# A change to a kernel

A Trainium2 kernel in Tile. Each change is traced through the code before it is run; then its result is given, and at the end why.

## The inputs

From the reference program:

~~~python
kernel_name = 'mk_recurrent_d1_jaxref_r4_d0d26a'
~~~

The reference program's inputs, by name, type and shape:

~~~text
L0_attn_x: float32 [16, 512, 256]
L0_attn_v_w: float32 [256, 256]
L0_attn_v_b: float32 [256]
L0_attn_out_w: float32 [256, 256]
L0_attn_out_b: float32 [256]
L0_attn_qmod_w: float32 [256, 16]
L0_attn_qmod_b: float32 [16]
L0_attn_kmod_w: float32 [256, 16]
L0_attn_kmod_b: float32 [16]
L0_attn_gate_w: float32 [256, 256]
L0_attn_gate_b: float32 [256]
L0_attn_mod_w: float32 [256, 128]
L0_attn_mod_b: float32 [128]
L0_attn_mod_basis: float32 [8, 16, 16]
L0_attn_freqs: float32 [16, 16, 8, 2]
L0_attn_amps: float32 [16, 16, 8]
L0_attn_phases: float32 [16, 16, 8]
L0_attn_cq_w: float32 [256, 128]
L0_attn_ck_w: float32 [256, 128]
L0_attn_ffn_w1: float32 [256, 1024]
L0_attn_ffn_b1: float32 [1024]
L0_attn_ffn_w2: float32 [1024, 256]
L0_attn_ffn_b2: float32 [256]
L0_attn_ln1_g: float32 [256]
L0_attn_ln1_b: float32 [256]
L0_attn_ln2_g: float32 [256]
L0_attn_ln2_b: float32 [256]
L0_ffn_w_gate: float32 [704, 256]
L0_ffn_w_up: float32 [704, 256]
L0_ffn_w_down: float32 [256, 704]
~~~

## The kernel

This version passes the check below. Parts that the changes do not touch are left out, as marked.

~~~python
import itertools
import math
from contextlib import ExitStack
import numpy as np
import concourse.bass as bass
import concourse.tile as tile
from concourse import mybir
from concourse.masks import make_identity
from concourse._compat import with_exitstack
F32 = mybir.dt.float32
I32 = mybir.dt.int32
F32R = mybir.dt.float32r
BF16 = mybir.dt.bfloat16
AF = mybir.ActivationFunctionType
ALU = mybir.AluOpType
AX = mybir.AxisListType
PSUM = bass.MemoryType.PSUM
DRAM = bass.MemoryType.DRAM
B, S, D = 16, 512, 256
H, M, W, R = 16, 16, 8, 8
HD = D // H
I_FF = 704
D_FF = 4 * D
ALPHA, MIX, STEP_A = 3.0, 0.15, 6.0
P = 128
NT = S // P
NC = D // P
CR = 8
SLOT = 32
VS = HD + 1
KS = 4 * CR + 4
KM = KS + 2
RV = 640
NEG = -1.0e30
LN_EPS = 1e-5
ROUND = 12582912.0
TURN = 6.283185
LEVEL = 6291456.0
EXPONENT = 0x7F800000
UNDER = 1.0 + 2.0**-22
@with_exitstack
def tile_block(ctx: ExitStack, tc: tile.TileContext, a: dict, pos: bass.AP, win: bass.AP, out: bass.AP):
    nc = tc.nc
    in_order = mybir.DependencyInfo(mybir.DependencyClass.NoSync, mybir.DependencyReason.DATA)
    class InOrder:
        def __init__(self, engine, fixed):
            self.engine, self.fixed, self.last = engine, fixed, None
        def follow(self, i):
            if self.fixed:
                if self.last is not None:
                    tc.add_manual_dep(i.ins, self.last.name, in_order, reason="order of an engine")
                self.last = i.ins
            return i
        def __getattr__(self, name):
            op = getattr(self.engine, name)
            return lambda *args, **kw: self.follow(op(*args, **kw))
    pe, dve, act = InOrder(nc.tensor, True), InOrder(nc.vector, False), InOrder(nc.scalar, False)
    def row_to_partitions(pool, src, n, name, eng=None):
        t = pool.tile([P, n], F32, name=name, tag=name)
        (eng or nc.sync).dma_start(out=t, in_=src.partition_broadcast(P))
        return t
    keep = ctx.enter_context(tc.tile_pool(name="keep", bufs=1))
    dram = ctx.enter_context(tc.tile_pool(name="scratch", bufs=1, space=DRAM))
    of_rows = keep.tile([P, B, 2, NT], F32, name="of_rows", tag="of_rows")
    rstd = [of_rows[:, b, 0, :] for b in range(B)]
    nmr = [of_rows[:, b, 1, :] for b in range(B)]
    ident = keep.tile([P, P], F32, name="ident", tag="ident")
    make_identity(nc, ident)
    mhalf = keep.tile([P, NT], F32, name="mhalf", tag="mhalf")
    nc.gpsimd.memset(mhalf, -0.5)
    rv = dram.tile([B, H, RV], F32, name="rv", tag="rv")
    sb = ctx.enter_context(tc.tile_pool(name="sb", bufs=1))
    ps_s = ctx.enter_context(tc.tile_pool(name="ps_s", bufs=1, space=PSUM))
    ps_c = ctx.enter_context(tc.tile_pool(name="ps_c", bufs=1, space=PSUM))
    ps = ctx.enter_context(tc.tile_pool(name="ps", bufs=5, space=PSUM))
    def load_x(b, t=None, by=nc.sync):
        if t is None:
            t = sb.tile([P, NT, D], F32, name=f"x_{b}", tag="x", bufs=2)
        by.dma_start(out=t, in_=a["x"][b].rearrange("(t p) d -> p t d", p=P))
        return t
    def statistics(mv, src):
        st = sb.tile([P, nc.vector.BN_STATS_DIM], F32, name="st", tag="st", bufs=2)
        dve.bn_stats(st, src)
        dve.bn_aggr(mv, st)
    def inverse_deviation(rs, var):
        nc.gpsimd.tensor_scalar(rs, var, LN_EPS, None, ALU.add)
        nc.gpsimd.tensor_tensor(rs, rs, mhalf[:, : rs.shape[1]], ALU.pow)
    def row_sums(b):
        return sb.tile([P, NT, 2], F32, name=f"mvx_{b}", tag="mvx", bufs=3)
    def statistics_of(b, x):
        mv = row_sums(b)
        for t in range(NT):
            statistics(mv[:, t, :], x[:, t, :])
        inverse_deviation(rstd[b], mv[:, :, 1])
        nc.gpsimd.tensor_scalar(nmr[b], mv[:, :, 0], -1.0, None, ALU.mult)
        nc.gpsimd.tensor_tensor(nmr[b], nmr[b], rstd[b], ALU.mult)
    def statistics_by_passes(b, x, junk):
        mv = row_sums(b)
# ... lines 99 to 108 left out
        nc.gpsimd.tensor_tensor(rstd[b], rstd[b], mhalf, ALU.pow)
        nc.gpsimd.tensor_tensor(nmr[b], mv[:, :, 0], rstd[b], ALU.mult)
        yield
    def layernorm(src, mean, rs, gain, bias):
        dve.scalar_tensor_tensor(src, src, mean, gain, ALU.subtract, ALU.mult)
        dve.scalar_tensor_tensor(src, src, rs, bias, ALU.mult, ALU.add)
    x_first = load_x(0)
    FR = 2 * 32 + H
    pos_sb = sb.tile([FR, S], F32, name="pos_sb", tag="ct0")
    fr = sb.tile([FR, M * W], F32, name="fr", tag="xqT")
    fr2 = sb.tile([H, M * W, 2], F32, name="fr2", tag="sl", bufs=2)
    dve.memset(pos_sb, 0.0)
    dve.memset(fr, 0.0)
    nc.sync.dma_start(out=fr2, in_=a["freqs"].rearrange("h m w c -> h (m w) c"))
    nc.sync.dma_start(out=fr[64:FR, :], in_=a["phases"].rearrange("h m w -> h (m w)"))
    for c in range(3):
        nc.sync.dma_start(out=pos_sb[32 * c : 32 * c + H, :], in_=pos[c].partition_broadcast(H))
    wq = keep.tile([P, NC, P], F32, name="wq", tag="wq")
    wk = keep.tile([P, NC, P], F32, name="wk", tag="wk")
    wm = keep.tile([P, NC, 2 * H], F32, name="wm", tag="wm")
    m_bias = keep.tile([P, 1], F32, name="m_bias", tag="m_bias")
    wv = keep.tile([P, NC, D], F32, name="wv", tag="wv")
    wo = keep.tile([P, NC, D], F32, name="wo", tag="wo")
    for w, name in ((wq, "cq_w"), (wk, "ck_w")):
        nc.scalar.dma_start(out=w, in_=a[name].rearrange("(c p) n -> p c n", p=P))
    for at, name in ((0, "qmod"), (H, "kmod")):
# ... lines 135 to 139 left out
    NF = D_FF // P
    w1 = keep.tile([P, NC, D_FF], F32, name="w1", tag="w1")
    w2 = keep.tile([P, NF, D], F32, name="w2", tag="w2")
    fb1 = keep.tile([P, NF], F32, name="fb1", tag="fb1")
    sums = keep.tile([P, P], F32R, name="sums", tag="sums")
    rows = keep.tile([P, 3, D], F32R, name="rows", tag="rows")
    NI = (I_FF + P - 1) // P
    wide = [keep.tile([P, NI * P], F32, name=f"wide{i}", tag=f"wide{i}") for i in range(2)]
    for t in wide:
        nc.gpsimd.memset(t[:, I_FF:], 0.0)
    wgT = keep.tile([P, NC, I_FF], F32, name="wgT", tag="wgT")
    wuT = keep.tile([P, NC, I_FF], F32, name="wuT", tag="wuT")
    wdT = keep.tile([P, NI, D], F32, name="wdT", tag="wdT")
    v_aug = [keep.tile([P, NT, H, VS], F32, name=f"va{i}", tag=f"va{i}") for i in range(2)]
    def fp4_stages(dst, src, n, width, eng=dve):
        nb = width // 16
        widest = 2 * D if width <= 2 * D else I_FF
        def temporary(name, columns):
            return sb.tile([P, widest // columns], F32, name=f"{name}{widest}", tag=f"{name}{widest}")[
                :n, : width // columns
            ]
        amax, scale, inv = (temporary(x, 16) for x in ("amax", "scale", "inv"))
        def blocks(t):
            return t.rearrange("p (n k) -> p n k", k=16)
        def per_block(t):
            return t.unsqueeze(2).to_broadcast([n, nb, 16])
        dve.tensor_reduce(amax, blocks(src), AX.X, ALU.max, apply_absolute_value=True)
        dve.tensor_scalar(inv, amax, UNDER / 6.0, UNDER * 1e-12, ALU.mult, ALU.max)
        dve.reciprocal(inv, inv)
        nc.gpsimd.tensor_tensor(blocks(dst), blocks(src), per_block(inv), ALU.mult)
        nc.gpsimd.tensor_scalar(scale, amax, 1.0 / 6.0, 1e-12, ALU.mult, ALU.max)
        yield
        m = sb.tile([P, I_FF], F32, name="m", tag="m")[:n, :width]
        dve.tensor_scalar(m.bitcast(I32), dst.bitcast(I32), EXPONENT, None, ALU.bitwise_and)
        dve.tensor_scalar(m, m, 1.0, LEVEL, ALU.max, ALU.mult)
        yield
        eng.tensor_tensor(dst, dst, m, ALU.add)
        yield
        eng.tensor_tensor(dst, dst, m, ALU.subtract)
        nc.gpsimd.tensor_tensor(blocks(dst), blocks(dst), per_block(scale), ALU.mult)
    def fp4(dst, src, n, width):
        for _ in fp4_stages(dst, src, n, width):
            pass
    def bank(name):
        return ps.tile([P, 512], F32, name=name, tag="mm")
    mm = pe.matmul
    def turn(dst, src, one=ident):
        pe.transpose(dst, src, one)
    mask = sb.tile([P, S], F32, name="mask", tag="mask")
    nc.gpsimd.memset(mask, 0.0)
    nc.gpsimd.affine_select(
        out=mask[:, S - P :], in_=mask[:, S - P :], pattern=[[-1, P]], compare_op=ALU.is_ge, fill=NEG,
        base=P - 1, channel_multiplier=-1,
    )
    q_d = [dram.tile([H, KS, S], F32, name=f"q_d{i}", tag=f"q_d{i}") for i in range(2)]
    k_d = [dram.tile([H, KM, S], F32, name=f"k_d{i}", tag=f"k_d{i}") for i in range(2)]
    units = sb.tile([2 * H, S], F32, name="units", tag="ct1")
    dve.memset(units, 1.0)
    own = 4 * CR
    for i in range(2):
        for image, at in ((q_d[i], own + 2), (k_d[i], own), (k_d[i], own + 4)):
            nc.sync.dma_start(out=image[:, at : at + 2, :], in_=units)
    cp = ps_c.tile([P, S], F32, name="cp", tag="cp")
    xns, vas, gates = {}, {}, {}
    later = []
    def caught_up():
        while later:
            later.pop(0)()
    BURSTS = (
        ((0, 0, 0),), ((1, 0, 0),), ((0, 1, 0), (0, 3, 384)), ((1, 1, 0), (1, 3, 384)), ((0, 2, 0), (1, 2, 256))
    )
    def biased(acc, i, lhs, rhs):
        mm(acc, sums, rows[:, i, :], start=True, stop=False)
        for c in range(len(lhs)):
            mm(acc, lhs[c], rhs[c], start=False, stop=(c == len(lhs) - 1))
    def rows_of(tiles, t):
        return tiles[t // 2][:, t % 2, :]
    def project(b, x):
        xns[b] = []
        for pair in range(2):
            xns[b].append(sb.tile([P, 2, D], F32, name=f"xn_{b}_{pair}", tag="xn", bufs=6))
# ... lines 221 to 225 left out
        xnT = sb.tile([P, NC, S], F32, name=f"xnT_{b}", tag="xnT")
# ... lines 227 to 235 left out
        def halves(name, tag):
            return tuple(
                sb.tile([P, S], F32R, name=f"{name}_{half}_{b}", tag=t, bufs=n)
                for half, t, n in (("hi", "hi", 2), ("lo", tag, 2 if tag == "lo" else 1))
            )
        def split(acc, hi, lo, flip, scale, bias, places):
            step = slice(None, None, -1) if flip else slice(None)
            if bias is None:
                act.activation(hi[:, step], acc, AF.Copy, scale=scale)
                op, by = ALU.mult, scale
            else:
                act.activation(hi[:, step], acc, AF.Identity, bias=bias)
                op, by = ALU.add, bias
            def rest():
                dve.scalar_tensor_tensor(lo[:, step], acc, by, hi[:, step].bitcast(F32), op, ALU.subtract)
                for half, to in zip((hi, lo), places):
                    for place in to:
                        nc.sync.dma_start(out=place, in_=half.bitcast(F32))
            later.append(rest)
# ... lines 255 to 258 left out
            def rest():
                dve.scalar_tensor_tensor(
                    lo[:, step], acc[:, :P], m_bias, hi[:, step].bitcast(F32), ALU.add, ALU.subtract
                )
                for t in range(NT):
                    to = (NT - 1 - t if flip else t) * P
                    nc.sync.dma_start(
                        out=image[:, at : at + 2, to : to + P],
                        in_=both[2 * H * t + p0 : 2 * H * t + p0 + H, :, :].bitcast(F32),
                    )
            later.append(rest)
        def projected(w, n):
            acc = bank(f"qk_{b}_{w.name}")
            for c in range(NC):
                mm(acc[:n], w[:, c, :], xnT[:, c, :], start=(c == 0), stop=(c == NC - 1))
            return acc
        qi, ki = q_d[b % 2], k_d[b % 2]
        def content(image, *which):
            return [image[:, CR * i : CR * (i + 1), :] for i in which]
# ... lines 278 to 290 left out
        ml = sb.tile([P, 4, P], F32R, name=f"ml_{b}", tag="lo", bufs=2)
        for i, p0, image, at, flip in ((0, 0, qi, own, True), (2, H, ki, own + 2, False)):
# ... lines 293 to 303 left out
    def operands(b, g):
        qs, ks = [], []
        for pair in range(2):
            qT = sb.tile([P, S], F32R, name=f"qT_{b}_{g}_{pair}", tag="qT", bufs=4)
            kT = sb.tile([P, S], F32R, name=f"kT_{b}_{g}_{pair}", tag="kT", bufs=4)
            for i in range(2):
                h = 4 * g + 2 * pair + i
                nc.sync.dma_start(out=qT[64 * i : 64 * i + KS, :].bitcast(F32), in_=q_d[b % 2][h])
                nc.sync.dma_start(out=kT[64 * i : 64 * i + KM, :].bitcast(F32), in_=k_d[b % 2][h])
            qs.append(qT)
            ks.append(kT)
        mx = sb.tile([P, 4, NT], F32, name=f"mx_{b}_{g}", tag="mx", bufs=2)
        return qs, ks, mx
    def scores(acc, burst, stationary, moving, rows_):
        for pair, block, at in burst:
            n = S - block * P
            for i in range(2):
                p0 = 64 * i
                mm(
                    acc[i][:, at : at + n],
                    stationary[pair][p0 : p0 + rows_, block * P : (block + 1) * P],
                    moving[pair][p0 : p0 + rows_, :n],
                    start=True,
                    stop=True,
                    skip_group_check=True,
                )
    def maxima(b, g, ops, k):
        qs, ks, mx = ops
        acc = [bank(f"ms_{b}_{g}_{k}_{i}") for i in range(2)]
        scores(acc, BURSTS[k], qs, ks, KS)
        for i in range(2):
            for pair, t, at in BURSTS[k]:
                n = S - t * P
                junk = sb.tile([P, S], BF16, name=f"junk_{b}_{g}_{pair}_{i}_{t}", tag="junk")
                dve.tensor_tensor_reduce(
                    junk[:, :n], acc[i][:, at : at + n], mask[:, S - n :], 1.0, -3.0e38, ALU.add, ALU.max,
                    mx[:, 2 * pair + i, t : t + 1],
                )
    def subtracted(b, g, ops):
        qs, ks, mx = ops
        n = 4 * NT
        mp = bank(f"mp_{b}_{g}")
        turn(mp[:n, :P], mx.rearrange("p h t -> p (h t)"))
        hi = sb.tile([n, P], F32R, name=f"mhi_{b}_{g}", tag="mhi")
        lo = sb.tile([n, P], F32R, name=f"mlo_{b}_{g}", tag="mlo")
        act.activation(hi, mp[:n, :P], AF.Copy, scale=-1.0)
        dve.scalar_tensor_tensor(lo, mp[:n, :P], -1.0, hi.bitcast(F32), ALU.mult, ALU.subtract)
        for pair in range(2):
            for i, half in enumerate((hi, lo)):
                nc.sync.dma_start(
                    out=qs[pair][KS + i :: 64, :].bitcast(F32).rearrange("h (t p) -> h t p", p=P),
                    in_=half[2 * pair * NT : 2 * (pair + 1) * NT, :].bitcast(F32),
                )
    def table_of(b, g):
        table = sb.tile([P, 4, S], F32, name=f"table_{b}_{g}", tag="table", bufs=2)
        line = rv[b, 4 * g, :]
        nc.sync.dma_start(out=table, in_=bass.AP(line.tensor, line.offset, [[1, P], [RV, 4], [1, S]]))
        return table
    def weights(b, g, ops, where, k):
        qs, ks, mx = ops
        burst = BURSTS[k]
        pairs = sorted({pair for pair, _, _ in burst})
        width = sum(S - j * P for pair, j, _ in burst if pair == pairs[0])
        first = (0, 0, 2, 2, 4)[k]
        if pairs[0] == 0:
            where[NT + first] = sb.tile(
                [P, 4, width], F32, name=f"pr_{b}_{g}_{first}", tag=f"pr{first // 2}", bufs=2 if first == 0 else 1
            )
        pr = where[NT + first]
        acc = ps_s.tile([P, 2, S], F32, name=f"ws_{b}_{g}_{k}", tag="ws")
        scores([acc[:, i, :] for i in range(2)], burst, ks, qs, KM)
        mine = slice(2 * pairs[0], 2 * pairs[-1] + 2)
        act.activation(
            pr[:, mine, :].rearrange("p (r i) n -> p r i n", i=2),
            acc[:, :, : width * len(pairs)].rearrange("p i (r n) -> p r i n", n=width),
            AF.Exp,
        )
        for pair, j, at in burst:
            if pair == pairs[0]:
                where[j] = pr[:, :, at : at + S - j * P]
    def tabled(where, table, k):
        heads = {pair for pair, _, _ in BURSTS[k]}
        mine = slice(2 * min(heads), 2 * max(heads) + 2)
        for j in sorted({j for _, j, _ in BURSTS[k]}):
            part = where[j][:, mine, :]
            nc.gpsimd.tensor_tensor(part, part, table[:, mine, j * P :], ALU.mult)
    def context(b, g, where):
        for j in range(NT):
            n = S - j * P
            for i in range(4):
                mm(
                    cp[SLOT * i : SLOT * i + VS, :n],
                    vas[b][:, j, 4 * g + i, :],
                    where[j][:, i, :],
                    start=(j == 0),
                    stop=(j == NT - 1),
                    skip_group_check=True,
                )
    def kept(b, g):
        ct = sb.tile([P, S], F32, name=f"ct_{b}_{g}", tag=f"ct{g}")
        act.copy(ct[:, ::-1], cp)
        cts.append(ct)
    def output(b, h, cts, half, mv):
        cTs = {}
        def normal(t):
            tp = bank(f"ctp_{b}_{t}").rearrange("p (h s) -> p h s", s=SLOT)
            for g in range(H // 4):
                turn(tp[:, 4 * g : 4 * g + 4, :].rearrange("p h s -> p (h s)"), cts[g][:, t * P : (t + 1) * P])
            rinv = sb.tile([P, H], F32, name=f"rinv_{b}_{t}", tag="rinv", bufs=2)
            dve.reciprocal(rinv, tp[:, :, HD])
            cx = sb.tile([P, H, HD], F32, name=f"cx_{b}_{t}", tag="cx", bufs=3)
            dve.tensor_tensor(cx, tp[:, :, 0:HD], rinv.unsqueeze(2).to_broadcast([P, H, HD]), ALU.mult)
            return cx.rearrange("p h d -> p (h d)")
        def turned(t, cx):
            t2 = bank(f"ct2_{b}_{t}")
            for c in range(NC):
                turn(t2[:, c * P : (c + 1) * P], cx[:, c * P : (c + 1) * P])
            cTs[t] = sb.tile([P, D], F32, name=f"cT_{b}_{t}", tag="cx", bufs=3)
            act.copy(cTs[t], t2[:, :D])
        def product(t):
            op = bank(f"op_{b}_{t}")
            cT = cTs[t]
            biased(op[:, :D], 1, [cT[:, c * P : (c + 1) * P] for c in range(NC)], [wo[:, c, :] for c in range(NC)])
            later.append(lambda: add(t, op))
        def add(t, op):
            dve.tensor_tensor(rows_of(h, t), op[:, :D], rows_of(h, t), ALU.add)
            statistics(mv[:, t, :], rows_of(h, t))
        first, second = 2 * half, 2 * half + 1
        cx = normal(first)
        yield 0.43
        cx2 = normal(second)
        yield 0.43
        turned(first, cx)
        yield 0.21
        turned(second, cx2)
        yield 0.21
        product(first)
        yield 0.96
        product(second)
        yield 0.96
    def normalised(b, h, half, mv):
        rs = sb.tile([P, 2], F32, name=f"rs1_{b}_{half}", tag="rs1")
        inverse_deviation(rs, mv[:, 2 * half : 2 * half + 2, 1])
        for i in range(2):
            t = 2 * half + i
            layernorm(rows_of(h, t), mv[:, t, 0:1], rs[:, i : i + 1], g1, b1)
            yield
    def turned_h(b, h, half):
        hT = sb.tile([P, NC, 2 * P], F32, name=f"hT_{b}_{half}", tag="hT")
        tp = bank(f"htp_{b}_{half}")
        for c in range(NC):
            for t in range(2):
                turn(tp[:, (2 * c + t) * P : (2 * c + t + 1) * P], rows_of(h, 2 * half + t)[:, c * P : (c + 1) * P])
        act.copy(hT.rearrange("p c t -> p (c t)"), tp)
        return hT
    def expand(b, half, hT):
        acts = []
        for f in range(NF):
            fp = bank(f"f1_{b}_{half}_{f}")
            for c in range(NC):
                mm(fp[:, : 2 * P], w1[:, c, f * P : (f + 1) * P], hT[:, c, :], start=(c == 0), stop=(c == NC - 1))
            acts.append(sb.tile([P, 2 * P], F32, name=f"act_{b}_{half}_{f}", tag="act", bufs=NF + 2))
            act.activation(acts[f], fp[:, : 2 * P], AF.Gelu, bias=fb1[:, f : f + 1])
        return acts
    def contract(b, h, half, acts, mv):
        def add(t, f2):
            dve.tensor_tensor(rows_of(h, t), f2[:, :D], rows_of(h, t), ALU.add)
            statistics(mv[:, t, :], rows_of(h, t))
        for t in range(2 * half, 2 * half + 2):
            f2 = bank(f"f2_{b}_{t}")
            at = (t % 2) * P
            mm(f2[:, :D], sums, rows[:, 2, :], start=True, stop=False)
            for f in range(NF):
                mm(f2[:, :D], acts[f][:, at : at + P], w2[:, f, :], start=False, stop=(f == NF - 1))
                if f == NF - 1:
                    later.append(lambda t=t, f2=f2: add(t, f2))
                if f % 2:
                    yield 0.88
    def finish(b, h, half, mv, gated):
        rs = sb.tile([P, 2], F32, name=f"rs2_{b}_{half}", tag="rs2")
        inverse_deviation(rs, mv[:, 2 * half : 2 * half + 2, 1])
        for i in range(2):
            t = 2 * half + i
            layernorm(rows_of(h, t), mv[:, t, 0:1], rs[:, i : i + 1], g2, b2)
            xr = sb.tile([P, D], F32, name=f"xr_{b}_{t}", tag="xr", bufs=1)
            nc.sync.dma_start(out=xr, in_=a["x"][b, t * P : (t + 1) * P, :])
            gt = gated[:, t, :]
            nc.gpsimd.tensor_tensor(gt, gt, rows_of(h, t), ALU.mult)
            nc.gpsimd.tensor_tensor(gt, gt, xr, ALU.add)
            nc.sync.dma_start(out=out[b, t * P : (t + 1) * P, :], in_=gt)
            yield
    HI = I_FF // 2
    def quantised(b, t):
        xq = sb.tile([P, 2, D], F32, name=f"xq_{b}_{t}", tag="xq", bufs=2)
        src = xns[b][t // 2].rearrange("p t d -> p (t d)")
        return xq, fp4_stages(xq.rearrange("p t d -> p (t d)"), src, P, 2 * D)
    def turned_x(b, t, xq):
        xq = xq[:, t % 2, :]
        tp = bank(f"xqtp_{b}_{t}")
        for c in range(NC):
            turn(tp[:, c * P : (c + 1) * P], xq[:, c * P : (c + 1) * P])
        xqTs[b, t] = sb.tile([P, D], F32, name=f"xqT_{b}_{t}", tag="xqT")
        act.copy(xqTs[b, t], tp[:, :D])
        yield 0.21
    def hidden(b, t, xqT):
        hid = wide[t % 2]
        def halves():
            for s in range(2):
                cut = slice(s * HI, (s + 1) * HI)
                if s == 1:
                    both = ps_s.tile([P, 2, S], F32, name=f"gu_{b}_{t}", tag="ws")
                    gp, up = both[:, 0, :], both[:, 1, :]
                else:
                    gp, up = bank(f"gp_{b}_{t}"), bank(f"up_{b}_{t}")
                for wT, acc in ((wgT, gp), (wuT, up)):
                    for c in range(NC):
                        mm(
                            acc[:, :HI],
                            xqT[:, c * P : (c + 1) * P],
                            wT[:, c, cut],
                            start=(c == 0),
                            stop=(c == NC - 1),
                        )
                sl = sb.tile([P, HI], F32, name=f"sl_{b}_{t}_{s}", tag="sl", bufs=2)
                act.activation(sl, gp[:, :HI], AF.Silu)
                dve.tensor_tensor(hid[:, cut], up[:, :HI], sl, ALU.mult)
                yield
        return hid, halves(), fp4_stages(hid[:, :I_FF], hid[:, :I_FF], P, I_FF, nc.gpsimd)
    def turned_hidden(b, t, hq):
        hqT = sb.tile([P, NI, P], F32, name=f"hqT_{b}_{t}", tag="hqT")
        for first, count in ((0, 4), (4, 2)):
            tp = bank(f"hqtp_{b}_{t}_{first}")
            for i in range(count):
                turn(tp[:, i * P : (i + 1) * P], hq[:, (first + i) * P : (first + i + 1) * P])
            act.copy(hqT[:, first : first + count, :].rearrange("p i t -> p (i t)"), tp[:, : count * P])
            hqTs[b, t] = hqT
            yield 0.43 if first == 0 else 0.21
    def gate(b, t, hqT):
        dp = bank(f"dp_{b}_{t}")
        for i in range(NI):
            mm(dp[:, :D], hqT[:, i, :], wdT[:, i, :], start=(i == 0), stop=(i == NI - 1))
        act.activation(gates[b][:, t, :], dp[:, :D], AF.Silu)
    def expect(function):
        act.activation(ready, mhalf[:, 0:1], function)
    FIRST_PLAN = (
        ("ccpd|ccpur|cdxr|cdr|cdr", "rrpp"),
        ("dddr|dcr|dcpr|dcrx|cyydd", "rrpp"),
        ("rp|px|rp|r|yy", "pp"),
        ("|px|t|yyt|tt", ""),
    )
    PLAN = ("cll|xcc|lly|ly|l", "llk|llxy|ly|lc|h", "ff|ff|fx|ffy|fyh", "ff|ff|fx|ffy|fy")
    def keeping(b, g):
        kept(b, g)
        yield 0.0
    def turning_h(b, half):
        turned_hs[half] = turned_h(b, xns[b], half)
        yield 0.43
    def take(pieces, count):
        yield from itertools.islice(pieces, count)
    amps_rows = sb.tile([H, M * W], F32, name="amps_rows", tag="mhi")
    nc.scalar.dma_start(out=amps_rows, in_=a["amps"].rearrange("h m w -> h (m w)"))
    def early(n, name):
        return sb.tile([P, D], F32, name=name, tag="act", bufs=NF + 2)[:n]
# ... lines 567 to 569 left out
    mb = sb.tile([P, 1], F32, name="mb", tag="mb")
    basis = sb.tile([P, M], F32, name="basis", tag="basis")
    window = sb.tile([P, S], F32, name="window", tag="hT")
    zeros = sb.tile([P, 2, RV - S], F32, name="zeros", tag="mlo")
# ... lines 574 to 576 left out
    plain = sb.tile([1, 3, D], F32, name="plain", tag="pr1")
    low = sb.tile([1, 3, D], F32R, name="low", tag="hqT")
    for i, name in enumerate(("v_b", "out_b", "ffn_b2")):
        nc.scalar.dma_start(out=plain[:, i, :], in_=a[name].rearrange("(o n) -> o n", o=1))
    dve.memset(rows.bitcast(F32), 0.0)
    dve.memset(sums.bitcast(F32), 1.0)
    statistics_of(0, x_first)
    act.copy(rows[0:1], plain)
    dve.tensor_tensor(low, plain, rows[0:1].bitcast(F32), ALU.subtract)
    nc.sync.dma_start(out=rows[1:2].bitcast(F32), in_=low.bitcast(F32))
    for t in v_aug:
        nc.gpsimd.memset(t, 1.0)
    pooled_first = sb.tile([P, NC], F32, name="pooled_first", tag="pooled_first")
    x_second = load_x(1)
    def raw_weights(name, parts):
        t = wide[int(name[-1]) % 2]
        for to, cut, src in parts:
            nc.sync.dma_start(out=t[to, cut], in_=src)
        return t
    every = slice(0, P)
    def gate_and_up_weights():
        last, half = 5 * P, I_FF - 5 * P
        both = ((a["w_gate"], wgT), (a["w_up"], wuT))
        def loaded(i):
            if i < 4:
                (src, wT), first = both[i % 2], i // 2 * 2
                parts = [(every, slice(k * D, (k + 1) * D), src[(first + k) * P : (first + k + 1) * P, :]) for k in range(2)]
                places = [(wT[:, :, first * P : (first + 2) * P], 0, 2 * P)]
            elif i == 4:
                parts = [(every, slice(k * D, (k + 1) * D), both[k][0][last - P : last, :]) for k in range(2)]
                places = [(both[k][1][:, :, last - P : last], k * P, P) for k in range(2)]
            else:
                parts = [(slice(k * half, (k + 1) * half), slice(0, D), both[k][0][last:, :]) for k in range(2)]
                places = [(both[k][1][:, :, last:], k * half, half) for k in range(2)]
            return i, raw_weights(f"raw_{i}", parts), D if i == 5 else 2 * D, places
        turning, coming = None, loaded(0)
# ... lines 613 to 623 left out
        yield 0.2
    def turn_weights(i, raw, width, places):
        tp = bank(f"wtp_{i}")
        rows_ = width // NC
        for k in range(width // D):
            for c in range(NC):
                turn(tp[:, c * rows_ + k * P : c * rows_ + (k + 1) * P], raw[:, k * D + c * P : k * D + (c + 1) * P])
        for to, at, n in places:
            act.copy(to, tp[:, :width].rearrange("p (c n) -> p c n", c=NC)[:, :, at : at + n])
# ... lines 633 to 635 left out
    for _ in take(beginning, 7):
        caught_up()
    ops = operands(0, 0)
    def banded(name, free, pattern, base, width):
        t = sb.tile([P] + free, F32, name=name, tag=name)
        nc.gpsimd.memset(t, 1.0)
        nc.gpsimd.affine_select(
            out=t, in_=t, pattern=pattern, compare_op=ALU.is_ge, fill=0.0, base=base, channel_multiplier=1
        )
        nc.gpsimd.affine_select(
            out=t, in_=t, pattern=[[-k, n] for k, n in pattern], compare_op=ALU.is_ge, fill=0.0,
            base=width - 1 - base, channel_multiplier=-1,
        )
        return t
# ... lines 650 to 661 left out
    own_rows = sb.tile([FR, H], F32, name="own_rows", tag="mdT")
    dve.memset(own_rows, 0.0)
    for c in range(3):
        at = slice(32 * c, 32 * c + H)
# ... lines 666 to 669 left out
    frs = sb.tile([FR, H, M * W], F32, name="frs", tag="pr0", bufs=2)
# ... lines 671 to 675 left out
    amp = sb.tile([P, H, 2 * M], F32, name="amp", tag="ct2")
# ... lines 677 to 686 left out
    def gate_tables(first, n, pT):
# ... lines 688 to 691 left out
        mdT = sb.tile([P, B], F32, name=f"mdT_{first}", tag="mdT")
# ... lines 693 to 700 left out
        mx = sb.tile([B, H], F32, name=f"gmx_{first}", tag="gmx")[:n]
# ... lines 702 to 704 left out
        sm = sb.tile([B, H], F32, name=f"gsm_{first}", tag="gsm")[:n]
# ... lines 706 to 714 left out
        dens = sb.tile([P, 2, S], F32, name=f"dens_{first}", tag="table", bufs=2)
# ... lines 716 to 736 left out
    pT_first = sb.tile([P, NC, 1], F32, name="pT_first", tag="pT_first")
    dve.tensor_scalar(pT_first[:, :, 0], pooled_first, 1.0 / S, None, ALU.mult)
    kernels = sb.tile([P, 2, S], F32, name="kernels", tag="gated", bufs=2)
    tables = gate_tables(0, 1, pT_first)
    next(gate_and_up)
    rests = {}
    for k in range(H // 2 + 1):
        if k < H // 2:
            rests[k] = sb.tile([P, 2, S], F32, name=f"rest{k}", tag="table", bufs=2)
            if k % 2:
                arg = ps_s.tile([P, 2, S], F32, name=f"arg{k}", tag="ws")
                places = [(arg, rests[k])]
                arg = [arg[:, e, :] for e in range(2)]
            else:
                arg = [bank(f"arg{k}_{e}") for e in range(2)]
                places = [(arg[e], rests[k][:, e, :]) for e in range(2)]
            for e in range(2):
                mm(arg[e], frs[:, 2 * k + e, :], pos_sb, start=True, stop=True)
            for src, rest in places:
                dve.tensor_scalar(rest, src, ROUND, None, ALU.add)
                dve.scalar_tensor_tensor(rest, rest, -ROUND, src, ALU.add, ALU.subtract)
        if k in (1, 3, 5):
            next(tables)
        if k in (2, 4, 6, 8):
            next(gate_and_up)
        if k > 0:
            k -= 1
            tag, bufs = (("pr1", 1), ("gated", 2))[k % 2]
            sines = sb.tile([P, 2, S], F32, name=f"sines{k}", tag=tag, bufs=bufs)
            act.activation(sines, rests[k], AF.Sin, scale=-TURN)
# ... lines 767 to 775 left out
    for _ in tables:
        pass
    for k in range(len(BURSTS)):
        maxima(0, 0, ops, k)
        next(beginning, None)
    subtracted(0, 0, ops)
    xq, stages = quantised(0, 0)
    for _ in stages:
        pass
    def down_weights(c):
        raw = wide[1]
        if c == 0:
            raw = sb.tile([P, NI * P], F32, name="raw_d", tag="hqT")
            nc.gpsimd.memset(raw[:, I_FF:], 0.0)
        nc.sync.dma_start(out=raw[:, :I_FF], in_=a["w_down"][c * P : (c + 1) * P, :])
        stages = fp4_stages(raw[:, :I_FF], raw[:, :I_FF], P, I_FF)
        for _ in range(3):
            next(stages)
            yield
        for _ in stages:
            pass
        yield
        for first, count in ((0, 4), (4, 2)):
# ... lines 799 to 808 left out
    b1 = row_to_partitions(keep, a["ln1_b"], D, "b1")
    g2 = row_to_partitions(keep, a["ln2_g"], D, "g2")
    b2 = row_to_partitions(keep, a["ln2_b"], D, "b2")
    nc.sync.dma_start(out=wo, in_=a["out_w"].rearrange("(c p) n -> p c n", p=P))
    pooled = early(B - 1, "pooled")
    seconds, pooled_rows = {}, [early(1, f"pooled_row{i}") for i in range(2)]
    def pool_of(b):
        acc = bank(f"pooled_{b}")
        for t in range(NT):
            mm(acc[:1, :D], rstd[b][:, t : t + 1], seconds[b][:, t, :], start=(t == 0), stop=(t == NT - 1))
        row = pooled_rows[b % 2]
        act.copy(row, acc[:1, :D])
        nc.sync.dma_start(out=pooled[b - 1 : b, :], in_=row)
    def load_ahead(b):
        place = None
        if b % 6 > 1:
            i = b % 6 - 2
            place = (w1, w2)[i // 2].rearrange("p c n -> p (c n)")[:, (i % 2) * NT * D : (i % 2 + 1) * NT * D]
            place = place.rearrange("p (t d) -> p t d", t=NT)
        seconds[b] = load_x(b, place, nc.sync if b < 7 else nc.scalar)
    def means():
        for b in range(1, B):
            pool_of(b)
            if b + 6 < B:
                load_ahead(b + 6)
            yield
    def gates_of_rest():
        shift = bank("shift")
        for t in range(NT):
            mm(shift[: B - 1, :1], of_rows[:, 1:, 1, t], sums[:, :1].bitcast(F32), start=(t == 0), stop=(t == NT - 1))
        dve.tensor_scalar(pooled, pooled, shift[: B - 1, :1], None, ALU.add)
        tp = bank("pooled_tp")
        for c in range(NC):
            turn(tp[:, c * B : c * B + B - 1], pooled[:, c * P : (c + 1) * P], ident[: B - 1, : B - 1])
        pT = sb.tile([P, NC, B - 1], F32, name="pT", tag="pT")
        act.activation(
            pT, tp[:, : NC * B].rearrange("p (c b) -> p c b", b=B)[:, :, : B - 1], AF.Copy, scale=1.0 / S
        )
        yield from gate_tables(1, B - 1, pT)
    seconds[1] = x_second
    for b in range(2, 7):
# ... lines 850 to 853 left out
    }
    def reading(letters):
        for letter in letters:
            b = reads.pop(0)
            if letter == "r":
                statistics_of(b, seconds[b])
                yield
            else:
                yield from statistics_by_passes(b, seconds[b], junk_row)
    reads = list(range(1, B))
    for _ in reading("RRRRRR"):
        pass
    for _ in range(2):
        next(first_hand["p"])
    first_hand["r"] = reading("RrrRrrrrr")
    STEPS = 4 * B
    waiting, hq, cts, turned_hs, acts, coming, mv = None, None, [], {}, {}, None, None
    xqTs, hqTs = {}, {}
    xqs = {0: xq}
    stages = iter(())
    ready = sb.tile([P, 1], F32, name="ready", tag="ready")
    ahead = operands(0, 1)
    dve.fixed = act.fixed = True
    for s in range(STEPS + NT):
        b, g = divmod(s, H // 4)
        old = b - 1
        attends, has_old = s < STEPS, b > 0
        following = divmod(s + 1, H // 4) if s + 1 < STEPS else None
        if waiting is not None:
            context(*waiting)
            if g != 1 or b == 0 or not attends:
                kept(*waiting[:2])
            waiting = None
        def pieces():
            nonlocal mv
            if g == 0:
                mv = sb.tile([P, NT, 2], F32, name=f"mv1_{old}", tag="mv1")
                for half in range(2):
                    yield from output(old, xns[old], cts[:4], half, mv)
            elif g == 1:
                turned_hs[0] = turned_h(old, xns[old], 0)
                yield
            else:
                if g == 2:
                    mv = sb.tile([P, NT, 2], F32, name=f"mv2_{old}", tag="mv2")
                yield from contract(old, xns[old], g - 2, acts[g - 2], mv)
                if g == 2:
                    turned_hs[1] = turned_h(old, xns[old], 1)
                    yield
            if hq is not None:
                yield from turned_hidden(*before, hq)
        if attends and g == 0:
            gates[b] = sb.tile([P, NT, D], F32, name=f"gated_{b}", tag="gated", bufs=2)
        plan = None
        if attends and has_old:
            if g == 0:
                mv = sb.tile([P, NT, 2], F32, name=f"mv1_{old}", tag="mv1")
            if g == 2:
                mv = sb.tile([P, NT, 2], F32, name=f"mv2_{old}", tag="mv2")
            hand = {
                "c": coming,
                "l": output(old, xns[old], cts[:4], g, mv) if g < 2 else None,
                "k": keeping(b, 0) if g == 1 else None,
                "f": contract(old, xns[old], g - 2, acts[g - 2], mv) if g > 1 else None,
                "x": turned_x(b, g, xqs[s // 2]),
                "y": turned_hidden(*before, hq),
                "h": turning_h(old, g - 1) if g in (1, 2) else None,
            }
            plan = PLAN[g].split("|")
        elif attends:
            if g == 0:
                coming = project(1, x_second)
            hand = {
                **first_hand, "c": coming, "x": turned_x(b, g, xqs[s // 2]),
                "y": turned_hidden(*before, hq) if g > 0 else None,
            }
            plan = FIRST_PLAN[g][0].split("|")
        if attends:
            where = {}
            early_table = s != -1
            if early_table:
                table = table_of(b, g)
            for k in range(len(BURSTS)):
                weights(b, g, ops, where, k)
                if early_table:
                    tabled(where, table, k)
                if following:
                    maxima(*following, ahead, k)
                caught_up()
                for letter in plan[k]:
                    next(hand[letter] or iter(()), None)
            if not early_table:
                table = table_of(b, g)
                for k in range(len(BURSTS)):
                    tabled(where, table, k)
            waiting = (b, g, where)
        for _ in () if plan else pieces():
            caught_up()
        caught_up()
        if has_old and (g == 1 or not attends):
            cts = cts[4:]
        norms = iter(())
        if has_old:
            if g < 2:
                norms = (
                    _ for half in ((g,) if attends else (0, 1) if g == 0 else ()) for _ in normalised(old, xns[old], half, mv)
                )
            else:
                norms = finish(old, xns[old], g - 2, mv, gates[old])
        gating = before if hq is not None else None
        hq = None
        pair, more = {1: (b, 2), 2: (b + 1, 0)}.get(g), iter(())
        if pair and pair[0] < B:
            xqs[(4 * pair[0] + pair[1]) // 2], more = quantised(*pair)
            next(more)
        if attends:
            hq, halves, stages = hidden(b, g, xqTs.pop((b, g)))
            before = (b, g)
            ops = ahead
            next(halves)
            if following:
                subtracted(*following, ahead)
            next(norms, None)
            next(norms, None)
            next(halves)
            next(stages)
            for _ in more:
                pass
            if has_old and g == 0 and b + 1 < B:
                for _ in take(coming, 2):
                    caught_up()
                caught_up()
            if has_old and g == 3 and b + 1 < B:
                for _ in coming:
                    pass
            if g == 3 and b + 2 < B:
                coming = project(b + 2, load_x(b + 2))
                next(coming)
        if gating:
            gate(*gating, hqTs.pop(gating))
        if has_old and g in (1, 2):
            acts[g - 1] = expand(old, g - 1, turned_hs[g - 1])
        if not attends:
            for _ in norms:
                pass
        if attends and not has_old:
            for _ in stages:
                pass
            for letter in FIRST_PLAN[g][1]:
                next(hand[letter], None)
                caught_up()
        if s == NT - 1:
            for w, name in ((w1, "ffn_w1"), (w2, "ffn_w2")):
                nc.sync.dma_start(out=w, in_=a[name].rearrange("(c p) n -> p c n", p=P))
        expect(AF.Exp)
        if s + 2 < STEPS:
            ahead = operands(*divmod(s + 2, H // 4))
        for _ in stages:
            pass
        for _ in norms:
            pass
_ATTN = [
    "x", "v_w", "v_b", "out_w", "out_b", "qmod_w", "qmod_b", "kmod_w", "kmod_b", "gate_w", "gate_b",
    "mod_w", "mod_b", "mod_basis", "freqs", "amps", "phases", "cq_w", "ck_w", "ffn_w1", "ffn_b1",
    "ffn_w2", "ffn_b2", "ln1_g", "ln1_b", "ln2_g", "ln2_b",
]
_INS = {f"L0_attn_{n}": n for n in _ATTN} | {f"L0_ffn_{n}": n for n in ("w_gate", "w_up", "w_down")}
def _shape_constants():
    d = np.arange(S - 1, -1, -1).astype(np.float32)
    p1 = d / np.float32(S)
    p2 = np.sign(d) * np.sqrt(d + np.float32(1e-6)) / np.float32(math.sqrt(S))
    pos = np.stack([p1, p2, np.ones_like(d)]).astype(np.float32)
    win = np.exp(-(d**2) / np.float32(2.0 * (S / 4.0) ** 2)).astype(np.float32)
    return pos, win
def kernel(**inputs):
    import concourse.bacc as _bacc
    from concourse.bass_utils import run_bass_kernel_spmd as _run
    nc = _bacc.Bacc("TRN2", target_bir_lowering=False, num_devices=1)
    arrays, args = {}, {}
    def add(name, value):
        value = np.ascontiguousarray(value)
        arrays[f"in_{name}_dram"] = value
        return nc.dram_tensor(
            f"in_{name}_dram", value.shape, mybir.dt.from_np(value.dtype), kind="ExternalInput"
        ).ap()
    for name, short in _INS.items():
        args[short] = add(name, inputs[name])
    pos, win = (add(n, v) for n, v in zip(("pos", "win"), _shape_constants()))
    out = nc.dram_tensor("out_0_dram", (B, S, D), F32, kind="ExternalOutput").ap()
    with tile.TileContext(nc) as tc:
        tile_block(tc, args, pos, win, out)
    r = _run(nc, [arrays], core_ids=[0])
    return r.results[0]["out_0_dram"]
~~~

## The check

Each version is built for the chip and then run in the instruction-level simulator with its race detector on. The run must end, and the outputs must be finite and agree with the reference within bounds. A version can fail by a data race, a semaphore race, a deadlock, NaN or inf, wrong values, a read of memory that it has not written, or a refusal by the build. The simulator fills memory that was never written with NaN and refuses most reads of bytes that still belong to an earlier tile. Tile gives a tile its slot at its first write; tiles of one tag take their slots in the order in which the code first writes them, while other ready work may be reordered; a deadlock over slots is found when the kernel is built.

## Change 1, to the kernel above

~~~diff
--- before.py
+++ after.py
@@ -151,7 +151,7 @@
     wuT = keep.tile([P, NC, I_FF], F32, name="wuT", tag="wuT")
     wdT = keep.tile([P, NI, D], F32, name="wdT", tag="wdT")
     v_aug = [keep.tile([P, NT, H, VS], F32, name=f"va{i}", tag=f"va{i}") for i in range(2)]
-    def fp4_stages(dst, src, n, width, eng=dve):
+    def fp4_stages(dst, src, n, width, engines=(dve, dve)):
         nb = width // 16
         widest = 2 * D if width <= 2 * D else I_FF
         def temporary(name, columns):
@@ -173,9 +173,9 @@
         dve.tensor_scalar(m.bitcast(I32), dst.bitcast(I32), EXPONENT, None, ALU.bitwise_and)
         dve.tensor_scalar(m, m, 1.0, LEVEL, ALU.max, ALU.mult)
         yield
-        eng.tensor_tensor(dst, dst, m, ALU.add)
+        engines[0].tensor_tensor(dst, dst, m, ALU.add)
         yield
-        eng.tensor_tensor(dst, dst, m, ALU.subtract)
+        engines[1].tensor_tensor(dst, dst, m, ALU.subtract)
         nc.gpsimd.tensor_tensor(blocks(dst), blocks(dst), per_block(scale), ALU.mult)
     def fp4(dst, src, n, width):
         for _ in fp4_stages(dst, src, n, width):
@@ -331,6 +331,7 @@
         qs, ks, mx = ops
         acc = [bank(f"ms_{b}_{g}_{k}_{i}") for i in range(2)]
         scores(acc, BURSTS[k], qs, ks, KS)
+        yield
         for i in range(2):
             for pair, t, at in BURSTS[k]:
                 n = S - t * P
@@ -493,6 +494,7 @@
             nc.sync.dma_start(out=out[b, t * P : (t + 1) * P, :], in_=gt)
             yield
     HI = I_FF // 2
+    ROUNDING = [[dve if e == "d" else nc.gpsimd for e in by] for by in ("dg", "gg", "dd", "dg")]
     def quantised(b, t):
         xq = sb.tile([P, 2, D], F32, name=f"xq_{b}_{t}", tag="xq", bufs=2)
         src = xns[b][t // 2].rearrange("p t d -> p (t d)")
@@ -528,7 +530,7 @@
                 act.activation(sl, gp[:, :HI], AF.Silu)
                 dve.tensor_tensor(hid[:, cut], up[:, :HI], sl, ALU.mult)
                 yield
-        return hid, halves(), fp4_stages(hid[:, :I_FF], hid[:, :I_FF], P, I_FF, nc.gpsimd)
+        return hid, halves(), fp4_stages(hid[:, :I_FF], hid[:, :I_FF], P, I_FF, ROUNDING[t])
     def turned_hidden(b, t, hq):
         hqT = sb.tile([P, NI, P], F32, name=f"hqT_{b}_{t}", tag="hqT")
         for first, count in ((0, 4), (4, 2)):
@@ -551,7 +553,7 @@
         ("rp|px|rp|r|yy", "pp"),
         ("|px|t|yyt|tt", ""),
     )
-    PLAN = ("cll|xcc|lly|ly|l", "llk|llxy|ly|lc|h", "ff|ff|fx|ffy|fyh", "ff|ff|fx|ffy|fy")
+    PLAN = ("cll!|xcc|lly|ly|l", "ll!k|llx|lyh|lcy|c", "ff|ff|fx|ffy|fyh", "ff|ff|fx|ffy|fy")
     def keeping(b, g):
         kept(b, g)
         yield 0.0
@@ -776,7 +778,8 @@
     for _ in tables:
         pass
     for k in range(len(BURSTS)):
-        maxima(0, 0, ops, k)
+        for _ in maxima(0, 0, ops, k):
+            pass
         next(beginning, None)
     subtracted(0, 0, ops)
     xq, stages = quantised(0, 0)
@@ -874,42 +877,19 @@
     ready = sb.tile([P, 1], F32, name="ready", tag="ready")
     ahead = operands(0, 1)
     dve.fixed = act.fixed = True
-    for s in range(STEPS + NT):
+    for s in range(STEPS):
         b, g = divmod(s, H // 4)
-        old = b - 1
-        attends, has_old = s < STEPS, b > 0
+        old, has_old = b - 1, b > 0
         following = divmod(s + 1, H // 4) if s + 1 < STEPS else None
         if waiting is not None:
             context(*waiting)
-            if g != 1 or b == 0 or not attends:
+            if g != 1 or not has_old:
                 kept(*waiting[:2])
-            waiting = None
-        def pieces():
-            nonlocal mv
-            if g == 0:
-                mv = sb.tile([P, NT, 2], F32, name=f"mv1_{old}", tag="mv1")
-                for half in range(2):
-                    yield from output(old, xns[old], cts[:4], half, mv)
-            elif g == 1:
-                turned_hs[0] = turned_h(old, xns[old], 0)
-                yield
-            else:
-                if g == 2:
-                    mv = sb.tile([P, NT, 2], F32, name=f"mv2_{old}", tag="mv2")
-                yield from contract(old, xns[old], g - 2, acts[g - 2], mv)
-                if g == 2:
-                    turned_hs[1] = turned_h(old, xns[old], 1)
-                    yield
-            if hq is not None:
-                yield from turned_hidden(*before, hq)
-        if attends and g == 0:
+        if g == 0:
             gates[b] = sb.tile([P, NT, D], F32, name=f"gated_{b}", tag="gated", bufs=2)
-        plan = None
-        if attends and has_old:
-            if g == 0:
-                mv = sb.tile([P, NT, 2], F32, name=f"mv1_{old}", tag="mv1")
-            if g == 2:
-                mv = sb.tile([P, NT, 2], F32, name=f"mv2_{old}", tag="mv2")
+        if has_old:
+            if g % 2 == 0:
+                mv = sb.tile([P, NT, 2], F32, name=f"mv{1 + g // 2}_{old}", tag=f"mv{1 + g // 2}")
             hand = {
                 "c": coming,
                 "l": output(old, xns[old], cts[:4], g, mv) if g < 2 else None,
@@ -920,7 +900,7 @@
                 "h": turning_h(old, g - 1) if g in (1, 2) else None,
             }
             plan = PLAN[g].split("|")
-        elif attends:
+        else:
             if g == 0:
                 coming = project(1, x_second)
             hand = {
@@ -928,75 +908,60 @@
                 "y": turned_hidden(*before, hq) if g > 0 else None,
             }
             plan = FIRST_PLAN[g][0].split("|")
-        if attends:
-            where = {}
-            early_table = s != -1
-            if early_table:
-                table = table_of(b, g)
-            for k in range(len(BURSTS)):
-                weights(b, g, ops, where, k)
-                if early_table:
-                    tabled(where, table, k)
-                if following:
-                    maxima(*following, ahead, k)
-                caught_up()
-                for letter in plan[k]:
+        where = {}
+        table = table_of(b, g)
+        for k in range(len(BURSTS)):
+            weights(b, g, ops, where, k)
+            tabled(where, table, k)
+            found = maxima(*following, ahead, k) if following else iter(())
+            next(found, None)
+            letters = plan[k] if "!" in plan[k] else "!" + plan[k]
+            for letter in letters:
+                if letter == "!":
+                    for _ in found:
+                        pass
+                    caught_up()
+                else:
                     next(hand[letter] or iter(()), None)
-            if not early_table:
-                table = table_of(b, g)
-                for k in range(len(BURSTS)):
-                    tabled(where, table, k)
-            waiting = (b, g, where)
-        for _ in () if plan else pieces():
-            caught_up()
+        waiting = (b, g, where)
         caught_up()
-        if has_old and (g == 1 or not attends):
+        if has_old and g == 1:
             cts = cts[4:]
         norms = iter(())
         if has_old:
-            if g < 2:
-                norms = (
-                    _ for half in ((g,) if attends else (0, 1) if g == 0 else ()) for _ in normalised(old, xns[old], half, mv)
-                )
-            else:
-                norms = finish(old, xns[old], g - 2, mv, gates[old])
+            norms = normalised(old, xns[old], g, mv) if g < 2 else finish(old, xns[old], g - 2, mv, gates[old])
         gating = before if hq is not None else None
-        hq = None
         pair, more = {1: (b, 2), 2: (b + 1, 0)}.get(g), iter(())
         if pair and pair[0] < B:
             xqs[(4 * pair[0] + pair[1]) // 2], more = quantised(*pair)
             next(more)
-        if attends:
-            hq, halves, stages = hidden(b, g, xqTs.pop((b, g)))
-            before = (b, g)
-            ops = ahead
-            next(halves)
-            if following:
-                subtracted(*following, ahead)
-            next(norms, None)
-            next(norms, None)
-            next(halves)
-            next(stages)
-            for _ in more:
+        hq, halves, stages = hidden(b, g, xqTs.pop((b, g)))
+        before = (b, g)
+        ops = ahead
+        next(halves)
+        if following:
+            subtracted(*following, ahead)
+        next(norms, None)
+        next(norms, None)
+        next(halves)
+        next(stages)
+        for _ in more:
+            pass
+        if has_old and g == 0 and b + 1 < B:
+            for _ in take(coming, 2):
+                caught_up()
+            caught_up()
+        if has_old and g == 3 and b + 1 < B:
+            for _ in coming:
                 pass
-            if has_old and g == 0 and b + 1 < B:
-                for _ in take(coming, 2):
-                    caught_up()
-                caught_up()
-            if has_old and g == 3 and b + 1 < B:
-                for _ in coming:
-                    pass
-            if g == 3 and b + 2 < B:
-                coming = project(b + 2, load_x(b + 2))
-                next(coming)
+        if g == 3 and b + 2 < B:
+            coming = project(b + 2, load_x(b + 2))
+            next(coming)
         if gating:
             gate(*gating, hqTs.pop(gating))
         if has_old and g in (1, 2):
             acts[g - 1] = expand(old, g - 1, turned_hs[g - 1])
-        if not attends:
-            for _ in norms:
-                pass
-        if attends and not has_old:
+        if not has_old:
             for _ in stages:
                 pass
             for letter in FIRST_PLAN[g][1]:
@@ -1010,8 +975,41 @@
             ahead = operands(*divmod(s + 2, H // 4))
         for _ in stages:
             pass
-        for _ in norms:
+    old = B - 1
+    h, gated = xns[old], gates[old]
+    x_last = load_x(old)
+    context(*waiting)
+    kept(*waiting[:2])
+    mv = sb.tile([P, NT, 2], F32, name="mv1_last", tag="mv1")
+    hand = [output(old, h, cts, half, mv) for half in range(2)] + [turned_hidden(*before, hq)]
+    for i in (0, 0, 2, 2, 1, 1, 0, 0, 1, 1):
+        next(hand[i])
+    gate(*before, hqTs.pop(before))
+    expect(AF.Gelu)
+    for half in range(2):
+        for _ in hand[half]:
             pass
+        caught_up()
+        for _ in normalised(old, h, half, mv):
+            pass
+    mv = sb.tile([P, NT, 2], F32, name="mv2_last", tag="mv2")
+    hT = turned_h(old, h, 0)
+    for half in range(2):
+        acts[half] = expand(old, half, hT)
+        if half == 0:
+            hT = turned_h(old, h, 1)
+        for i, _ in enumerate(contract(old, h, half, acts[half], mv)):
+            if i % 4 < 3:
+                continue
+            caught_up()
+            t = 2 * half + i // 4
+            rs = sb.tile([P, 2], F32, name=f"rs_last_{t}", tag="rs2")
+            inverse_deviation(rs[:, :1], mv[:, t : t + 1, 1])
+            layernorm(rows_of(h, t), mv[:, t, 0:1], rs[:, :1], g2, b2)
+            gt = gated[:, t, :]
+            dve.tensor_tensor(gt, gt, rows_of(h, t), ALU.mult)
+            dve.tensor_tensor(gt, gt, x_last[:, t, :], ALU.add)
+            nc.sync.dma_start(out=out[old, t * P : (t + 1) * P, :], in_=gt)
 _ATTN = [
     "x", "v_w", "v_b", "out_w", "out_b", "qmod_w", "qmod_b", "kmod_w", "kmod_b", "gate_w", "gate_b",
     "mod_w", "mod_b", "mod_basis", "freqs", "amps", "phases", "cq_w", "ck_w", "ffn_w1", "ffn_b1",
~~~

### Trace

1. Hunks in order.
 - `fp4_stages`: `eng` becomes the pair `engines`, one for the add and one for the subtract on `dst` and `m`.
 - `maxima`: becomes a generator that yields after its matmuls, so its two "mm" banks stay open until resumed.
 - `ROUNDING`: four engine pairs, indexed by `t` in `hidden`.
 - `PLAN`: `!` marks where the maxima are read in g=0 and g=1. In g=1 `h`, `y` and `c` move, and one `c` is added.
 - The early `maxima` call is drained with a for loop.
 - Main loop: 64 trips instead of 68. `pieces`, `attends`, `early_table` and the final `norms` drain go.
 - New tail for batch 15: tags "x", "mv1", "cx", "mm", "hT", "act", "mv2", "rs2", and writes of `out[15]`.

2. Rounding engines. `t` is g, 0 to 3, and `ROUNDING` has four entries: "dg" gives vector add and GpSimd subtract, "gg" both GpSimd, "dd" both vector. Operands are `hid[:, :I_FF]` and `m`, both fp32 in SBUF, so GpSimd is legal. Is the rounding the same? Each half is a plain fp32 add or subtract with the result written to fp32 `dst`, and both engines already ran this pair (default vector, hidden GpSimd). `m` has one slot: `for _ in more` finishes the 512-wide user before the final `for _ in stages` opens the 704-wide one. Closed. `down_weights` passes no engine in its printed lines. Any call inside the omitted part of `gate_and_up_weights` is unseen.

3. Unread generators? There are two printed callers of `maxima`. One is a full for loop. The other is `found`, resumed at every `!`. `letters = plan[k] if "!" in plan[k] else "!" + plan[k]` guarantees one `!` even for an empty entry such as `FIRST_PLAN[3]` k=0. At s=63 `found` is empty. `mx` is complete before `subtracted`, which follows the k loop. Closed.

4. Banks at g=0, k=0, "cll!", with five "mm" slots. PE order: ms_0, ms_1, the `c` piece, turns of ctp_0, turns of ctp_1. Vector order is fixed: reciprocal and multiply on ctp_0, the same on ctp_1, then the maxima reads. Could ctp_1 starve? Open at that point are two ms banks, what `c` holds, and ctp_0, whose reads come before the maxima reads. With one or two banks for `c`, ctp_0 is at worst the fifth and is freed without help from PE. It fits. At g=1 the same holds without `c`. `k` follows `!`, and `kept(b, 0)` reuses "ct0" after both normals have read the old tile.

5. Items left in `later` from the g=3 drain of `coming` would now flush after "cll". What the late pieces of `project` push is left out. In the old code they also stayed open beside two ms banks. The printed lines show no overflow, but this stays a residual risk.

6. Letter counts for g=1: `l` 2+2+1+1 = 6, matching the six yields of `output`. `y` at k=2 and k=3 gives both `turned_hidden` pieces before `gate`. `h` at k=2 reads rows 0 and 1, normalised in the g=0 step, and its hT is read by `expand` at the end of g=1. `x` at k=1 precedes `xqTs.pop`. At k=3 the product bank, the `c` bank and a `y` bank freed by a ScalarE copy are followed by two ms banks: at most five with two for `c`. The extra `c` only advances a piece formerly run at g=3. The old batch's `v_aug` readers were issued at the start of g=0, in `context(*waiting)`. Nothing printed contradicts it.

7. Removed drain `for _ in norms`. `normalised` and `finish` each yield after i=0 and i=1. The two `next(norms, None)` do all work, including the `out` DMA of the second row block. Nothing is lost.

8. `kept` and `cts`. For batch 15, `cts = cts[4:]` at g=1 leaves [ct0]. Steps g=2 and g=3 add ct1 and ct2, and the tail adds ct3 after `context(*waiting)`. That makes four, as `output` needs. `later` is empty, since `caught_up()` follows the last k.

9. Tail and "cx", three slots. The sequence 0,0,2,2,1,1,0,0,1,1 opens cx_0, cx_1, cx_2, cx_3, then cT_0 to cT_3. Does cx_3 deadlock?
 - Its vector write needs cx_0 released, by `turned(0)` on PE.
 - PE order before that is only the turns of ctp_3, which need `cts` and a bank, not cx_3. So PE reaches `turned(0)`.
 - cT_0 needs cx_1 released: `turned(1)`, next on PE. It needs a bank, with ctp_3 and ct2_0 open at most.
 - cT_1 needs cx_2 released by `turned(2)`. cT_2 needs cx_3 released by `turned(3)`.
 - cT_3 needs cT_0 released by `product(0)`. On PE that comes after the gate matmuls. ScalarE runs cT_3 before the gate's Silu, so ct2_3 and dp both stay open while `product(0)` takes op_0: three banks, and op_1 would be four.
 `product(0)` needs only cT_0, `wo`, `sums` and `rows`. No cycle.

10. Yields in the tail: each output gets 4 of 6 nexts, then is drained. `turned_hidden` gets exactly 2 of 2, so no StopIteration, and `hqTs[before]` exists for `hqTs.pop(before)`. `add` runs in `caught_up()` before `normalised`.

11. Feed-forward tail. hT half 0 is read by `expand` before `turned_h(old, h, 1)` reuses the slot. `acts` has 10 slots: half 1 opens eight after PE has passed contract 0. `contract` yields 8 times: i=3 gives t=2*half, i=7 gives t=2*half+1. At i=3 the add is already in `later`, since it is appended at f=7 before the yield. `rs[:, :1]` is written before `layernorm` reads it, and column 1 is never read. `mhalf[:, :1]` matches in shape.

12. `x_last = load_x(15)` takes a "x" slot whose old tile was consumed by `project`. Its layout "p t d" matches `x_last[:, t, :]`. The repeated name x_15 resembles x_6, created by both `load_ahead` and the main loop. `out[15]` gets all four t, with gate times row plus x as in `finish`. `gated[:, 3]` is written by the tail `gate` before its read.

13. Space: no new tag or larger tile appears, and `mv1`, `mv2`, `rs2` and `x` keep their sizes.

14. Weighing. No certain fault was found. The riskiest new access is cx_3 in the tail, closed by `turned(0)` depending on nothing the blocked vector queue must still give. Next is the held ms pair under "cll!", closed by the normals' reads preceding it. The remaining doubt is bank use inside the omitted `project` lines, which would show as a deadlock at build. The forecast is a pass.

Verdict before the run: it passes the check (chance of passing: 82 in 100).

### Result

The version passed the check.

## Why change 1 passed

A near version deadlocked:

~~~text
DeadlockException: Deadlock detected!
Tile act_15_1_2_19657 (needed by I-19658, InstActivation from kernel.py::56) is waiting for a slot of tag 'act' of pool 'sb' (bufs=10); all of that tag's slots are held by act_15_0_0_19600, act_15_0_1_19605, act_15_0_2_19610, act_15_0_3_19615, act_15_0_4_19620, act_15_0_5_19625, act_15_0_6_19630, act_15_0_7_19635, act_15_1_0_19647, act_15_1_1_19652.
Tile f1_15_1_7_19679 (needed by I-19680, InstMatmult from kernel.py::56) is waiting for a slot of tag 'mm' of pool 'ps' (bufs=5); all of that tag's slots are held by f1_15_1_2_19654, f1_15_1_3_19659, f1_15_1_4_19664, f1_15_1_5_19669, f1_15_1_6_19674.
[cut]
~~~

From that version to this one:

~~~diff
--- before.py
+++ after.py
@@ -993,8 +993,10 @@
         for _ in normalised(old, h, half, mv):
             pass
+    mv = sb.tile([P, NT, 2], F32, name="mv2_last", tag="mv2")
+    hT = turned_h(old, h, 0)
     for half in range(2):
-        acts[half] = expand(old, half, turned_h(old, h, half))
-    mv = sb.tile([P, NT, 2], F32, name="mv2_last", tag="mv2")
-    for half in range(2):
+        acts[half] = expand(old, half, hT)
+        if half == 0:
+            hT = turned_h(old, h, 1)
         for i, _ in enumerate(contract(old, h, half, acts[half], mv)):
             if i % 4 < 3:
~~~

The place most likely to break is the last batch's feed-forward. Tag "act" has `bufs=NF + 2` = 10 slots, and each `expand` writes NF = 8 tiles. PE is kept in program order.

In the near version both `expand` calls stood before any `contract`. Half 0 held eight slots, and `act_15_1_0` and `act_15_1_1` took the last two. `act_15_1_2` needed a half-0 tile released, but its readers, the matmuls of `contract` for half 0, stood later on PE. The five "mm" banks filled with `f1_15_1_2` to `f1_15_1_6`, whose Gelu calls could not write. PE stopped at `f1_15_1_7` and never reached those readers. The message lists exactly these holders.

Here `acts[half] = expand(old, half, hT)` and the `contract` loop share one `for half` body. All readers of half 0 therefore precede the first matmul of `expand` for half 1, and the slots come free without help from later PE work. `hT = turned_h(old, h, 1)` comes after half 0's `expand` has issued its readers of the single "hT" slot.

The deciding rule is from the code and the message: a slot must not wait on a reader queued behind an instruction that itself waits for that slot, directly or, as here, through a PSUM bank.

On a chip. No chip run of this version is shown, and a pass in the simulator leaves that open.

The trace in hindsight. The forecast was right. Step 11 decided it: ten "act" slots, and half 1 "opens eight after PE has passed contract 0". Step 14 nevertheless ranked `cx_3` as the riskiest access and did not name the "act" slots; the near run shows how tight those are. One detail of step 1 is false: in g=1 the old `c` stays at k=3 and only `h` and `y` move, while the added `c` stands at k=4; the forecast does not rest on it. Step 5, the bank counts for `c` in steps 4 and 6, and step 12's "consumed by `project`" rest on left-out lines of `project`. The pass settles those doubts for the build and simulator only.

To carry over. When a tail batches producer stages ahead of their consumers on an in-order PE queue, count the tiles written before the first consumer is issued against the tag's `bufs`, and count the PSUM banks left open meanwhile.
